# A change to a kernel

A Trainium2 kernel in raw Bass. Each change is traced through the code before it is run; then its result is given, and at the end why.

## The inputs

From the reference program:

~~~python
kernel_name = 'mk_xattn_seq_d4_seqx_r4_67b0c2'
~~~

The reference program's inputs, by name, type and shape:

~~~text
x: float32 [32, 128, 1024]
ctx_4096: float32 [32, 128, 1024]
mask_Bx1x4096_ff1: float32 [32, 1, 1024]
L0_xattn_W_in: float32 [384, 128]
L0_xattn_b_in: float32 [384]
L0_xattn_W_out: float32 [128, 128]
L0_xattn_b_out: float32 [128]
L1_xattn_W_in: float32 [384, 128]
L1_xattn_b_in: float32 [384]
L1_xattn_W_out: float32 [128, 128]
L1_xattn_b_out: float32 [128]
L2_xattn_W1: float32 [6, 6]
L2_xattn_g1: float32 [6]
L2_xattn_b1: float32 [6]
L2_xattn_W2: float32 [3, 6]
L2_xattn_g2: float32 [3]
L2_xattn_b2: float32 [3]
L2_xattn_W3: float32 [1, 3]
L2_xattn_g3: float32 [1]
L2_xattn_b3: float32 [1]
L3_xattn_W_in: float32 [384, 128]
L3_xattn_b_in: float32 [384]
L3_xattn_W_out: float32 [128, 128]
L3_xattn_b_out: float32 [128]
~~~

## The kernel

This version passes the check below. Parts that the changes do not touch are left out, as marked.

~~~python
import itertools
from contextlib import ExitStack
import numpy as np
import concourse.bass as bass
from concourse import mybir
F32 = mybir.dt.float32
BF16 = mybir.dt.bfloat16
U16 = mybir.dt.uint16
ALU = mybir.AluOpType
ACT = mybir.ActivationFunctionType
AX = mybir.AxisListType
N, C, T = 32, 128, 1024
# ... lines 13 to 20 left out
LAYERS = 3
KEY_BUFS = 3
BPB = 2
# ... lines 24 to 26 left out
PAIRS = T // (2 * CHUNK)
BSTEPS = LAYERS * PAIRS
STEPS = BPB * BSTEPS
# ... lines 30 to 36 left out
SQUARE_AT, SPLIT_AT, MASK_AT = 5, 17, 20
# ... lines 38 to 42 left out
LOW_AT, TABLE_AT, HIGH_AT, OWN_AT = 4, 5, 11, 12
LOW_OUT_AT, LOW_IN_AT = 5, 6
HOT_AT, FETCH_AT, SELECT_AT = 8, 10, 12
APART_AT, R2_AT, YX_AT, ABS_AT, RATIO_AT, ANGLE_AT, TURN_AT, SPH_AT = 34, 36, 39, 41, 42, 44, 46, 47
TAIL = SPH_AT + 1
GROUPS = 32
NF = NT * GROUPS
# ... lines 50 to 53 left out
def real(i, r, per):
    return not isinstance(i, int) or 0 <= i * per + r < BODY * per
def uses_of_step(i, s):
    uses = []
    u, w = s // BSTEPS, s // PAIRS
    if real(i, s, STEPS):
        for h in XX_AT.get(s % BSTEPS, ()):
            if real(i, u + 1, BPB):
                uses.append(("xx", u + 1, h))
        part = s % PAIRS - 2
        if part >= 0 and real(i, w + 1, PASSES):
            uses.append((PARTS[part][0], w + 1, PARTS[part][1]))
    r = s - LAG_O
    if real(i, r, STEPS) and r % 4 == 3:
# ... lines 68 to 96 left out
def at_least(i, count, before):
    return max(count, before) if isinstance(i, int) else count
def flat(ap):
    return ap.rearrange("p a b -> p (a b)")
START = 1
# ... lines 102 to 104 left out
def attention_and_neighbours(nc, dram, keep):
    with ExitStack() as es:
# ... lines 107 to 111 left out
        def sem(name):
            counts.append(es.enter_context(nc.semaphore(name)))
            return counts[-1]
# ... lines 115 to 118 left out
        neg3 = sb("neg3", [3, 1])
# ... lines 120 to 128 left out
        mask = sb("mask", [128, BPB, T])
# ... lines 130 to 133 left out
        mask_row = sb("mask_row", [3, BPB, T], BF16)
# ... lines 135 to 154 left out
        nbr_t = sb("nbr_t", [128, NF], U16)
        high_u = sb("high_u", [128, NF], U16)
        high = sb("high", [128, NF, 2], BF16)
        iota8 = sb("iota8", [128, 8], BF16)
        turns = sb("turns", [128, 2])
        oh_b = sb("oh_b", [128, NF, 8], BF16)
# ... lines 161 to 167 left out
        apart = sb("apart", [128, 3, NF])
        sqr = sb("sqr", [128, 3, NF])
        r2 = sb("r2", [128, 2, NF])
        r2m = sb("r2m", [128, 2, NF])
        root = sb("root", [128, 2, NF])
        good = sb("good", [128, 2, NF])
        degen = sb("degen", [128, 2, NF])
        yy = sb("yy", [128, 2, NF])
        xx = sb("xx", [128, 2, NF])
        big, ratio = sqr[:, 0:2, :], apart[:, 0:2, :]
        angle = sb("angle", [128, 2, NF])
        hot, ay, ax, flag, sph = low_all, r2, r2m, r2, angle
        turn, quarter, down_sign, left_sign, left_half = good, degen, yy, xx[:, 1, :], xx[:, 0, :]
# ... lines 181 to 190 left out
        mask_in = [sem(f"mask_in{u}") for u in range(BPB)]
# ... lines 192 to 199 left out
        mask_row_ready = sem("mask_row_ready")
        keys_in = [sem(f"keys_in{b}") for b in range(KEY_BUFS)]
        bias_ready = sem("bias_ready")
        scored = sem("scored")
# ... lines 204 to 225 left out
        low_step = sem("low_step")
        low_ready = sem("low_ready")
        high_pair = sem("high_pair")
        high_ready = sem("high_ready")
# ... lines 230 to 244 left out
        root_ready = sem("root_ready")
        degen_ready = sem("degen_ready")
        signs_ready = sem("signs_ready")
        yx_step = sem("yx_step")
        yx_ready = sem("yx_ready")
# ... lines 250 to 255 stand in the diff
        sph_ready = sem("sph_ready")
        sph_out = sem("sph_out")
        passed = sem("passed")
        CONSTS = [(ident, dram["ident"]), (pick3, dram["pick3"]), (ones3, dram["ones3"]),
                  (neg3, dram["neg3"]), (half_neg, dram["half_neg"]), (pow_half, dram["pow_half"]), (iota_p, dram["iota_p"]), (iota8, dram["iota8"]), (turns, dram["turns"])]
# ... lines 261 to 263 left out
        def landed(eng, arrivals, i, u):
            eng.wait_ge(arrivals[u % BPB], START + (i + u // BPB + 1) * 16)
# ... lines 266 to 275 left out
        def place(r):
            return (r // PAIRS) % LAYERS, r // BSTEPS
        def y_half(w):
            return w % 2
        def lagging(i, s, at):
            v, rest_of = divmod(s - BSTEPS - at, BSTEPS)
            return v if rest_of == 0 and real(i, v, BPB) else None
        def lagging_tile(i, s, at):
            v, rest_of = divmod(s - BSTEPS - at, BSTEPS)
            if rest_of % SPAN or not real(i, v, BPB):
                return None
            return v, rest_of // SPAN
        def alone(eng):
            eng.sem_inc(passed, 1)
        block = es.enter_context(nc.Block())
        @block.sync
        def _(sp):
            for u in range(BPB):
# ... lines 294 to 303 left out
                sp.dma_start(mask[:, u, :], dram["mask"][u].broadcast_to([128, T])).then_inc(mask_in[u], 16)
                sp.dma_start(xb[:, u, :], dram["x"][u]).then_inc(x_in[u], 16)
            def columns_out(i, ub):
                copied(sp, i, ("xx", ub, 0))
                alone(sp)
                copied(sp, i, ("xx", ub, 1))
                alone(sp)
                sp.wait_ge(table_ready, at_least(i, START + i * BPB + ub - 1, START))
                alone(sp)
                sp.dma_start(dram["half_norms"][i * BPB + ub], vrow[0:1, :]).then_inc(cols_out, 16)
                for c, row in enumerate((0, 2, 1)):
                    sp.dma_start(pts[:, ub % BPB, :].rearrange("p (t c) -> p t c", c=3)[:, :, c],
                                 dram["ctx"][i * BPB + ub][row].rearrange("(t p) -> p t", p=128), allow_slow_non_contiguous=True).then_inc(pts_in[ub % BPB], 16)
            def columns_in(i, ub):
                sp.wait_ge(cols_out, START + (i * BPB + ub + 1) * 16)
                alone(sp)
                sp.wait_ge(pd_copied, at_least(i, START + i * 2 * TILES + 2 * NT * (ub - 1), START))
                alone(sp)
                sp.dma_start(xcol[:, ub % BPB, :], dram["half_norms"][i * BPB + ub, 0].rearrange("(t p) -> p t", p=128), allow_slow_non_contiguous=True).then_inc(cols_in[ub % BPB], 16)
            def keys_of_heads(i, pair):
                w, part = pair // (PAIRS // 2), pair % (PAIRS // 2)
                copied(sp, i, ("k", w, part // 2))
                alone(sp)
                sp.wait_ge(scored, at_least(i, START + i * STEPS + 2 * (pair - KEY_BUFS + 1), START))
                alone(sp)
# ... lines 329 to 337 left out
            def more(i, v):
                return real(i, v + BPB, BPB)
            def step(i, s):
                if real(i, s, STEPS) and s % 2 == 0 and real(i, s // 2 + KEY_BUFS - 1, STEPS // 2):
                    keys_of_heads(i, s // 2 + KEY_BUFS - 1)
                ub = s // BSTEPS + 1
                if real(i, s, STEPS) and real(i, ub, BPB):
                    if s % BSTEPS == COLS_OUT_AT:
                        columns_out(i, ub)
                    if s % BSTEPS == COLS_IN_AT:
                        columns_in(i, ub)
                v = lagging(i, s, 0)
                if v is not None:
                    b = i * BPB + v
                    if more(i, v):
                        sp.wait_ge(pd_ready, START + i * 2 * TILES + 2 * NT * (v + 1))
                        alone(sp)
                        sp.dma_start(ctx[:, v % BPB, :], dram["ctx"][b + BPB]).then_inc(ctx_in[v % BPB], 16)
                    sp.wait_ge(applied[1], START + b + 1)
                    alone(sp)
                    sp.dma_start(dram["x2"][b], xb[:, v % BPB, :]).then_inc(x2_out[v % BPB], 16)
                v = lagging(i, s, 1)
                if v is not None and more(i, v):
                    landed(sp, x2_out, i, v)
                    alone(sp)
                    sp.dma_start(xb[:, v % BPB, :], dram["x"][i * BPB + v + BPB]).then_inc(x_in[v % BPB], 16)
                v = lagging(i, s, LOW_OUT_AT)
                if v is not None:
                    b = i * BPB + v
                    sp.wait_ge(topped, START + (b + 1) * NT)
                    alone(sp)
                    sp.dma_start(dram["nbr"][b], nbr[:, v % BPB, :, :].rearrange("p t k -> p (t k)")).then_inc(nbr_out, 16)
                    sp.wait_ge(low_ready, START + b + 1)
                    alone(sp)
# ... lines 372 to 374 left out
                v = lagging(i, s, 6)
                if v is not None:
                    b = i * BPB + v
                    sp.wait_ge(masked, START + b + 1)
                    alone(sp)
                    sp.dma_start(dram["y3"][b], y_b[:, y_half(LAYERS * v + 2), :]).then_inc(y3_out, 16)
                    if more(i, v):
                        sp.dma_start(mask[:, v % BPB, :], dram["mask"][b + BPB].broadcast_to([128, T])).then_inc(mask_in[v % BPB], 16)
                v = lagging(i, s, OWN_AT)
                if v is not None:
                    b = i * BPB + v
                    sp.wait_ge(apart_ready, START + b)
                    alone(sp)
# ... lines 388 to 391 left out
                v = lagging(i, s, SPH_AT)
                if v is not None:
# ... lines 394 to 396 left out
                    alone(sp)
# ... lines 398 to 402 left out
            alone(sp)
# ... lines 404 to 408 left out
        def _(pe):
# ... lines 410 to 414 left out
            def squares(i, ub, h):
                bank = claim(i, ("xx", ub, h))
                landed(pe, ctx_in, i, ub)
                pe.wait_ge(squared, START + i * BPB + ub + 1)
                pe.matmul(bank, half_neg[:, :], sq[:, h * HALF:(h + 1) * HALF], start=True, stop=True).then_inc(pj_ready, 1)
            def projection(i, name, pw, h):
                pu, pj = pw // LAYERS, pw % LAYERS
                landed(pe, ctx_in, i, pu)
# ... lines 423 to 452 left out
            def step(i, s):
                u, w, p = s // BSTEPS, s // PAIRS, s % PAIRS
                if real(i, s, STEPS):
                    bank = SC[:, s % 2, :]
                    if p == 0:
                        pe.wait_ge(mask_row_ready, START + i * BPB + u + 1)
                        copied(pe, i, ("v", w, 0))
                        copied(pe, i, ("v", w, 1))
                    pe.wait_ge(exped, at_least(i, START + i * STEPS + s - 1, START))
                    pe.wait_ge(keys_in[s // 2 % KEY_BUFS], START + (i * (STEPS // 2 // KEY_BUFS) + s // 2 // KEY_BUFS + 1) * 128)
                    toks = p * 2 * CHUNK
                    for ch in range(2):
                        here = slice(toks + ch * CHUNK, toks + (ch + 1) * CHUNK)
                        pe.matmul(bank[64 * ch:64 * ch + 64, :].rearrange("p (h k) -> p h k", h=H), ones3[:, 0:CHUNK],
                                  mask_row[:, u, here].unsqueeze(1).to_broadcast([3, H, CHUNK]), start=True, stop=False, skip_group_check=True)
# ... lines 468 to 472 left out
                    last.then_inc(scored, 1)
# ... lines 474 to 478 left out
                if real(i, s, STEPS) and s % SPAN < 2:
# ... lines 480 to 487 left out
                if real(i, r, STEPS):
# ... lines 489 to 494 left out
                if real(i, r, STEPS):
# ... lines 496 to 505 left out
                if real(i, r, STEPS) and r % 4 == 3:
                    projected(i, r)
                for e in range(2):
                    at = lagging_tile(i, s, FETCH_AT + e)
                    if at is not None:
# ... lines 511 to 518 left out
        def _(act):
            act.wait_ge(consts_in, START + 16 * NCONST)
            act.wait_ge(zeroed, START + 2)
            act.activation(k_bias[:, :], b_in[:, :, 1], ACT.Identity, scale=DH ** -0.5).then_inc(bias_ready, 1)
# ... lines 523 to 526 left out
            def square(i, ub, first):
                landed(act, ctx_in, i, ub)
                if not first:
                    act.wait_ge(pj_ready, START + use_count(i, ("xx", ub - 1, 1), 1))
                    act.wait_ge(dist_row_ready, START + i * BPB + ub)
                act.activation(sq[:, :], ctx[:, ub % BPB, :], ACT.Square).then_inc(squared, 1)
            def squares(i, ub, h):
                bank, free = produced(i, ("xx", ub, h))
                act.wait_ge(dist_row_ready, START + i * BPB + ub)
                act.wait_ge(cols_out, START + (i * BPB + ub) * 16)
                act.activation(vrow[:, h * HALF:(h + 1) * HALF], bank, ACT.Identity).then_inc(free, 1)
            def projection(i, name, pw, h):
                done = at_least(i, START + i * STEPS + PAIRS * (pw - 1), START)
                if name != "v":
                    act.wait_ge(scored, done)
                    bank, free = produced(i, (name, pw, h))
                    here = slice(h * HALF, (h + 1) * HALF)
                    if name == "q":
                        act.activation(q_t[:, pw % 2, here], bank, ACT.Identity, bias=b_in[:, pw % LAYERS, 0:1]).then_inc(free, 1)
                    else:
                        act.activation(k_t[:, pw % 2, here], bank, ACT.Identity, scale=DH ** -0.5, bias=k_bias[:, pw % LAYERS:pw % LAYERS + 1]).then_inc(free, 1)
# ... lines 548 to 550 left out
                for e in range(2):
                    src = bank[64 * e:64 * e + 64, :].rearrange("p (m d) -> p m d", d=DH)
                    dst = v_b[64 * e:64 * e + 64, pw % 2, 8 * h:8 * h + 8, :].rearrange("p m (g e d) -> p (m g) e d", g=4, e=2)[:, :, e, :]
                    last = act.activation(dst, src, ACT.Identity)
                last.then_inc(free, 1)
            def load_low(i, v, t):
                tile = (i * BPB + v) * NT + t
                act.wait_ge(low_out, START + (i * BPB + v + 1) * 64)
                act.wait_ge(fetched, at_least(i, START + 2 * (tile - 1), START))
                alone(act)
                act.dma_start(low_all[:, t % 2, :], dram["low"][i * BPB + v][t:t + 1].broadcast_to([128, GROUPS * 128])).then_inc(low_in[t % 2], 16)
            def step(i, s):
                u = s // BSTEPS
                if real(i, s, STEPS) and s % BSTEPS == SQUARE_AT and real(i, u + 1, BPB):
# ... lines 565 to 570 left out
                if real(i, s, STEPS) and s % SPAN < 2:
                    tt, h = s // SPAN, s % SPAN
                    act.wait_ge(pd_ready, START + i * 2 * TILES + 2 * tt + h + 1)
                    act.wait_ge(topped, at_least(i, START + i * TILES + tt - DIST_BUFS + 1, START))
                    if tt % NT == 0 and h == 0:
                        landed(act, cols_in, i, u)
                    act.activation(dist[:, tt % DIST_BUFS, h * HALF:(h + 1) * HALF], PD[:, :], ACT.Identity,
                                   bias=xcol[:, u, tt % NT:tt % NT + 1]).then_inc(pd_copied, 1)
                if real(i, s, STEPS):
                    act.wait_ge(maxed, START + i * STEPS + s + 1)
                    act.wait_ge(transposed, at_least(i, START + i * STEPS + s - 3, START))
                    act.wait_ge(recip_ready, at_least(i, START + i * STEPS + s - 1, START))
# ... lines 583 to 587 left out
                if real(i, r, STEPS):
                    act.wait_ge(transposed, START + i * STEPS + r + 1)
                    act.wait_ge(pv_ready, at_least(i, START + i * STEPS + r - 1, START))
                    act.activation(prob_t[:, r % 2, :], PT[:, :], ACT.Identity).then_inc(pt_ready, 1)
                r = s - LAG_PV
                if real(i, r, STEPS):
                    act.wait_ge(pv_ready, START + i * STEPS + r + 1)
                    if r % 4 == 0 and real(i, r - 8, STEPS):
                        act.wait_ge(pj_ready, START + use_count(i, ("y", (r - 8) // PAIRS, ((r - 8) % PAIRS) // 4), 1))
                    act.activation(o_t[:, (r // 4) % 2, (r % 4) * 128:(r % 4 + 1) * 128], OP[:, r % 2, :], ACT.Identity,
                                   bias=b_in[:, (r // PAIRS) % LAYERS, 2:3]).then_inc(o_ready, 1)
                r = s - LAG_LN
                if real(i, r, STEPS) and r % PAIRS == PAIRS - 1 and place(r)[0] < 2:
                    jj, uu = place(r)
                    act.wait_ge(rstd_ready, START + i * 2 * BPB + 2 * uu + jj + 1)
                    act.activation(xb[:, uu % BPB, :], y_b[:, y_half(r // PAIRS), :], ACT.Identity, scale=rstd[:, jj, 1:2], bias=rstd[:, jj, 2:3]).then_inc(applied[jj], 1)
                for e in range(2):
                    at = lagging_tile(i, s, FETCH_AT + e)
                    if at is not None:
                        tile = (i * BPB + at[0]) * NT + at[1]
                        act.wait_ge(fetched, START + 2 * tile + e + 1)
                        act.wait_ge(selected, at_least(i, START + tile - 1, START))
                        act.activation(picked[:, at[1] % 2, e * HALF_G:(e + 1) * HALF_G], G[:, 0:HALF_G], ACT.Identity).then_inc(picked_ready, 1)
                for t in range(2):
                    v = lagging(i, s, LOW_IN_AT + 2 * t)
                    if v is not None:
                        load_low(i, v, t)
                at = lagging_tile(i, s, SELECT_AT)
                if at is not None and at[1] + 2 < NT:
                    load_low(i, at[0], at[1] + 2)
                v = lagging(i, s, APART_AT + 1)
                if v is not None:
                    act.wait_ge(apart_ready, START + i * BPB + v + 1)
                    act.activation(sqr[:, :, :], apart[:, :, :], ACT.Square).then_inc(sqr_ready, 1)
                v = lagging(i, s, R2_AT + 2)
                if v is not None:
# ... lines 624 to 627 left out
                v = lagging(i, s, ABS_AT)
                if v is not None:
                    act.wait_ge(yx_ready, START + i * BPB + v + 1)
                    act.activation(ay[:, :, :], yy[:, :, :], ACT.Abs)
                    act.activation(ax[:, :, :], xx[:, :, :], ACT.Abs).then_inc(abs_ready, 1)
                v = lagging(i, s, ABS_AT + 1)
                if v is not None:
                    b = i * BPB + v
                    act.wait_ge(abs_ready, START + b + 1)
                    act.activation(down_sign[:, :, :], yy[:, :, :], ACT.Sign, scale=SIGN_SCALE, bias=turns[:, 0:1])
# ... lines 638 to 646 stand in the diff
                if v is not None:
                    act.wait_ge(ratio_ready, START + i * BPB + v + 1)
                    act.wait_ge(sph_out, START + (i * BPB + v) * 48)
                    act.activation(angle[:, :, :], ratio[:, :, :], ACT.Arctan).then_inc(angle_ready, 1)
            square(0, 0, True)
            for name, rel, h in FIRST_USES:
                if name == "xx":
# ... lines 654 to 658 left out
        def _(pool):
# ... lines 660 to 664 left out
            def split_row(i, ub, part, prior):
                row = dist_row[:, ub % BPB, :]
                if prior is None:
# ... lines 668 to 670 left out
                alone(pool)
                if part == 0:
                    copied(pool, i, ("xx", ub, 0))
                    copied(pool, i, ("xx", ub, 1))
                    if real(i, ub - BPB, BPB):
                        pool.wait_ge(pd_ready, START + i * 2 * TILES + 2 * NT * (ub - BPB + 1))
                    alone(pool)
                    last = pool.tensor_copy(row[0:96, :], vrow[0:96, :])
                if part == 1:
                    last = pool.tensor_tensor(rest[0:96, :], vrow[0:96, :], row[0:96, :], ALU.subtract)
# ... lines 681 to 684 left out
                if part == 4:
                    last = pool.tensor_tensor(rest[64:96, :], rest[64:96, :], row[64:96, :], ALU.subtract)
                if part == SPLITS:
                    pool.tensor_copy(row[64:96, :], rest[64:96, :]).then_inc(dist_row_ready, 1)
                    pool.wait_ge(dist_row_ready, START + i * BPB + ub + 1)
# ... lines 690 to 697 stand in the diff
                    pr = prob[:, r % 4, :].rearrange("p (h k) -> p h k", h=8)
                    pool.tensor_tensor(pr, pr, row_rec[:, r % 2, :].unsqueeze(2).to_broadcast([128, 8, CHUNK]), ALU.mult).then_inc(normed, 1)
                part = s % BSTEPS - SPLIT_AT
                if real(i, s, STEPS) and 0 <= part <= SPLITS and real(i, u + 1, BPB):
                    split_row(i, u + 1, part, START + i * STEPS + r + 1)
                r = s - LAG_Y
                if real(i, r, STEPS) and r % 4 == 3 and place(r)[0] < 2:
# ... lines 705 to 708 left out
                    if jj == 0:
                        landed(pool, x_in, i, uu)
# ... lines 711 to 714 left out
                if real(i, r, STEPS) and r % PAIRS == PAIRS - 1 and place(r)[0] < 2:
# ... lines 716 to 719 left out
                    alone(pool)
                    pool.tensor_scalar(rstd[:, jj, 0:1], moments[:, jj, 1:2], 1.0, EPS, ALU.mult, ALU.add).then_inc(pool_ln, 1)
                    pool.wait_ge(pool_ln, START + norm * 2 + 1)
                    pool.tensor_tensor(rstd[:, jj, 1:2], rstd[:, jj, 0:1], pow_half[:, :], ALU.pow).then_inc(pool_ln, 1)
                    pool.wait_ge(pool_ln, START + norm * 2 + 2)
                    alone(pool)
                    pool.tensor_scalar(rstd[:, jj, 2:3], moments[:, jj, 0:1], rstd[:, jj, 1:2], -1.0, ALU.mult, ALU.mult).then_inc(rstd_ready, 1)
# ... lines 727 to 732 stand in the diff
                features(i, s)
            def make_table(i, v):
                b = i * BPB + v
                n = 0
                def then(ins):
# ... lines 738 to 741 left out
                    alone(pool)
                pool.wait_ge(fetched, at_least(i, START + (b - 1) * 2 * NT, START))
                pool.wait_ge(pts_in[v % BPB], START + (i + v // BPB + 1) * 48)
                alone(pool)
                src, dst = pts[:, v % BPB, :], table[:, v % BPB, :, :]
                then(pool.tensor_copy(dst[:, 0, :], src))
                then(pool.tensor_tensor(left[:, 0, :], src, dst[:, 0, :], ALU.subtract))
                then(pool.tensor_copy(dst[:, 1, :], left[:, 0, :]))
                then(pool.tensor_tensor(left[:, 1, :], left[:, 0, :], dst[:, 1, :], ALU.subtract))
                pool.tensor_copy(dst[:, 2, :], left[:, 1, :]).then_inc(table_ready, 1)
            def select(i, v, t):
# ... lines 753 to 760 left out
                mine = oh_b[:, t * GROUPS:(t + 1) * GROUPS, :].unsqueeze(3).to_broadcast([128, GROUPS, 8, 3])
                if t == 0:
                    pool.wait_ge(high_ready, START + i * BPB + v + 1)
                pool.wait_ge(picked_ready, START + 2 * tile + 2)
                then(pool.tensor_tensor(view, view, mine, ALU.mult))
# ... lines 766 to 768 left out
            def features(i, s):
                v = lagging(i, s, APART_AT)
                if v is not None:
# ... lines 772 to 774 left out
                    pool.tensor_tensor(apart[:, :, :], rel[:, :, :, :].rearrange("p c t g -> p c (t g)"),
                                       own[:, :, :, :].rearrange("p c t g -> p c (t g)"), ALU.subtract).then_inc(apart_ready, 1)
                v = lagging(i, s, R2_AT)
                if v is not None:
# ... lines 779 to 784 left out
                    alone(pool)
                    pool.tensor_scalar(r2m[:, :, :], r2[:, :, :], TINY, None, ALU.max)
                    pool.tensor_scalar(good[:, :, :], r2[:, :, :], TINY, None, ALU.is_ge).then_inc(good_ready, 1)
                v = lagging(i, s, YX_AT)
                if v is not None:
                    b = i * BPB + v
                    pool.wait_ge(good_ready, START + b + 1)
                    alone(pool)
                    pool.tensor_scalar(degen[:, :, :], good[:, :, :], -1.0, 1.0, ALU.mult, ALU.add).then_inc(degen_ready, 1)
                    pool.tensor_tensor(yy[:, :, :], apart[:, 1:3, :], good[:, :, :], ALU.mult)
                    pool.wait_ge(root_ready, START + b + 1)
                    pool.tensor_tensor(xx[:, 0, :], root[:, 1, :], good[:, 0, :], ALU.mult)
                v = lagging(i, s, YX_AT + 1)
                if v is not None:
                    b = i * BPB + v
                    pool.tensor_tensor(xx[:, 1, :], apart[:, 0, :], good[:, 1, :], ALU.mult).then_inc(yx_step, 1)
                    pool.wait_ge(yx_step, START + b + 1)
                    pool.wait_ge(degen_ready, START + b + 1)
                    alone(pool)
                    pool.tensor_tensor(xx[:, :, :], xx[:, :, :], degen[:, :, :], ALU.add).then_inc(yx_ready, 1)
                v = lagging(i, s, ANGLE_AT)
                if v is not None:
# ... lines 807 to 813 stand in the diff
                    pool.tensor_tensor(angle[:, :, :], angle[:, :, :], turn[:, :, :], ALU.mult).then_inc(turn_step, 1)
                v = lagging(i, s, TURN_AT)
                if v is not None:
                    b = i * BPB + v
                    pool.wait_ge(turn_step, START + b * TURN_LINKS + 1)
                    alone(pool)
                    pool.tensor_tensor(angle[:, :, :], angle[:, :, :], quarter[:, :, :], ALU.add).then_inc(turn_step, 1)
                    pool.wait_ge(turn_step, START + b * TURN_LINKS + 2)
                    pool.tensor_tensor(angle[:, 1, :], angle[:, 1, :], left_sign[:, :], ALU.mult).then_inc(turn_step, 1)
                    pool.wait_ge(turn_step, START + b * TURN_LINKS + 3)
                    pool.tensor_tensor(angle[:, 1, :], angle[:, 1, :], left_half[:, :], ALU.add).then_inc(turn_step, 1)
                v = lagging(i, s, SPH_AT)
                if v is not None:
                    b = i * BPB + v
                    pool.wait_ge(turn_step, START + b * TURN_LINKS + 4)
                    alone(pool)
# ... lines 830 to 843 stand in the diff
                def counted_before(part, at):
                    first = i * TILES + new
                    ops = [op for group in TOP_PARTS[:part] + (" ".join(TOP_PARTS[part].split()[:at]),) for op in group.split()]
                    ops = sum(op[0] in "MR" and begun or op[0] in "mr" and ended for op in ops)
                    return ops if isinstance(i, int) and first == 0 else first * LINKS - 3 + ops
                def after(what):
                    for p, group in enumerate(TOP_PARTS):
                        if what in group.split():
                            dve.wait_ge(top_step, START + counted_before(p, group.split().index(what) + 1))
                            alone(dve)
                for at, op in enumerate(TOP_PARTS[part].split()):
# ... lines 855 to 859 left out
                    if op == "M0":
                        dve.wait_ge(pd_copied, START + 2 * (i * TILES + tt) + 2)
                        alone(dve)
                    if op == "m2":
                        dve.wait_ge(top_step, START + counted_before(0, 0))
                        alone(dve)
# ... lines 866 to 873 left out
                    else:
                        if t == 0 and k == 0:
                            dve.wait_ge(nbr_out, at_least(i, START + (i * BPB + uu - 1) * 16, START))
                            alone(dve)
                        last = dve.max_index(nbr[:, uu % BPB, t, k * 8:(k + 1) * 8], best, row)
                        if op == "i3":
                            last.then_inc(topped, 1)
            def step(i, s):
                u = s // BSTEPS
                if real(i, s, STEPS):
# ... lines 884 to 891 stand in the diff
                    dve.wait_ge(normed, at_least(i, START + i * STEPS + r - 1, START))
                    dve.reciprocal(row_rec[:, r % 2, :], row_sum[:, r % 2, :]).then_inc(recip_ready, 1)
                r = s - LAG_Y
                if real(i, r, STEPS) and r % 4 == 3:
                    jj, uu = place(r)
# ... lines 897 to 907 left out
                    dve.scalar_tensor_tensor(y_b[:, y_half(r // PAIRS), half], PJ[:, use_parity(i, use), :], b_out[:, jj:jj + 1], mask[:, uu % BPB, half],
                                             ALU.add, ALU.mult).then_inc(pj_free[use_parity(i, use)], 1)
# ... lines 910 to 914 left out
                if real(i, r, STEPS) and r % PAIRS == PAIRS - 1 and place(r)[0] < 2:
# ... lines 916 to 921 left out
                    alone(dve)
                    dve.bn_aggr(moments[:, jj, :], stats[:, :, :]).then_inc(moments_ready, 1)
                r = s - LAG_TOP
                if real(i, r, STEPS) or real(i, r - SPAN, STEPS):
                    neighbours(i, r)
                v = lagging(i, s, LOW_AT)
                if v is not None:
                    indices(i, v)
                v = lagging(i, s, HIGH_AT)
                if v is not None:
                    b = i * BPB + v
                    dve.wait_ge(high_pair, START + b + 1)
                    dve.wait_ge(selected, START + b * NT)
                    wide = [128, NF, 4, 2]
                    dve.tensor_tensor(oh_b[:, :, :].rearrange("p n (m two) -> p n m two", two=2), high[:, :, :].unsqueeze(2).to_broadcast(wide),
                                      iota8[:, :].rearrange("p (m two) -> p m two", two=2).unsqueeze(1).to_broadcast(wide), ALU.is_equal).then_inc(high_ready, 1)
                at = lagging_tile(i, s, HOT_AT)
                if at is not None:
# ... lines 940 to 942 left out
                    alone(dve)
                    dve.tensor_scalar(hot[:, t % 2, :], low_all[:, t % 2, :], iota_p[:, 0:1], None, ALU.is_equal).then_inc(hot_ready, 1)
                v = lagging(i, s, RATIO_AT)
                if v is not None:
                    b = i * BPB + v
                    dve.wait_ge(abs_ready, START + b + 1)
                    dve.tensor_tensor(big[:, :, :], ax[:, :, :], ay[:, :, :], ALU.max).then_inc(big_step, 1)
                    dve.wait_ge(big_step, START + b + 1)
                    alone(dve)
# ... lines 952 to 959 stand in the diff
                def link(ins):
# ... lines 961 to 967 stand in the diff
                here = nbr[:, v % BPB, :, :].rearrange("p t k -> p (t k)")
                dve.tensor_scalar(low_u[:, :], here, 127, None, ALU.bitwise_and)
# ... lines 970 to 978 stand in the diff
LOADS = (0, 4, 12, 20, K)
PARTS_S = 4
SHARE = N * NT // PARTS_S
BN_ROW = (("W1", 36), ("W2", 18), ("W3", 3), ("g1", 6), ("g2", 3), ("g3", 1), ("b1", 6), ("b2", 3), ("b3", 1))
BN_TABLES = (N, ROWS, 3, 128)
BANKS = 7
SERIAL = ["weights"] + [f"{what}{n}" for n in (1, 2, 3) for what in ("local", "mean", "spread", "var_sum", "var", "inv", "gain")]
def batch_norms(nc, dram, keep):
    att = keep["att"]
    with ExitStack() as es:
# ... lines 989 to 992 left out
        def sem(name):
            return es.enter_context(nc.semaphore(name))
        S = sb("sph_rows", [128, 4, K, NF])
# ... lines 996 to 1134 left out
        def _(pool):
            pool.memset(minus_half[:, :], -0.5).then_inc(plink, 1)
            pool.wait_ge(plink, 1)
            for n, (rows, width) in enumerate(((ROWS, 2), (ROWS, 1), (128, 1))):
                wait(pool, f"var{n + 1}")
                pool.tensor_scalar(var_eps[0:rows, 0:width], var[0:rows, 0:width], 1.0, EPS, ALU.mult, ALU.add).then_inc(plink, 1)
# ... lines 1141 to 1143 left out
        def _(act):
            wait(act, "gain1")
            for x in range(PIECES + 3):
                if x < PIECES:
                    if x >= 3:
                        act.wait_ge(z2_ready, x - 2)
                    for half in range(2):
                        act.wait_ge(z1_ready, 2 * PIECES + 2 * x + half + 1)
                        act.activation(h1[:, x % 3, half, :], Z[0:ROWS, 2 * (x % 2) + half, :], ACT.Identity, scale=gain[0][0:ROWS, half:half + 1],
                                       bias=shift[0][0:ROWS, half:half + 1]).then_inc(u1_ready, 1)
                w = x - 3
                if w >= 0:
                    act.wait_ge(z2_seen, w + 1)
                    act.activation(piece(w), Z[0:ROWS, 4 + w % 3, :], ACT.Identity).then_inc(z2_kept, 1)
            wait(act, "gain2")
            for m in range(PAIRS_K + 2):
                if m < PAIRS_K:
                    act.activation(pair(m), pair(m), ACT.Identity, scale=gain[1][0:ROWS, 0:1], bias=shift[1][0:ROWS, 0:1]).then_inc(u2_ready, 1)
                w = m - 2
                if w >= 0:
                    act.wait_ge(z3_ready, w + 1)
                    act.activation(kept(w), Z[:, w % BANKS, :], ACT.Identity).then_inc(z3_kept, 1)
# ... lines 1166 to 1168 left out
            for x in range(PARTS_S):
                mine = att[:, x * SHARE:(x + 1) * SHARE, 0:K].rearrange("p (b t) k -> p b t k", t=NT)
                share = SHARE // NT
                act.activation(mine, by_row[:, x * share:(x + 1) * share], ACT.Identity, scale=gain[2][:, 0:1],
# ... lines 1173 to 1178 left out
        def _(dve):
            n = 0
            def link(ins):
                nonlocal n
                n += 1
                ins.then_inc(dlink, 1)
                dve.wait_ge(dlink, n)
            link(dve.memset(L3[:, :, :, :], 0.0))
            dve.wait_ge(par_in, 16 * 2)
            link(dve.tensor_reduce(w1s[:, :], w1[:, :, 3:6], AX.X, ALU.add))
            link(dve.tensor_tensor(v1[:, :, :], w1[:, :, 0:3], w1[:, :, 3:6], ALU.add))
            link(dve.scalar_tensor_tensor(v1[:, :, :], w1s[:, :].unsqueeze(2).to_broadcast([128, 6, 3]), -1.0 / 3.0, v1[:, :, :], ALU.mult, ALU.add))
            def own_block(dst, spread, src):
                wide = list(spread.shape)
                mine = chan
                for _ in range(len(wide) - 2):
                    mine = mine.unsqueeze(1)
                link(dve.tensor_tensor(spread, src, mine.to_broadcast(wide), ALU.mult))
                link(dve.tensor_reduce(dst, spread, AX.X, ALU.add))
# ... lines 1198 to 1205 left out
            dve.tensor_tensor(L1[:, :, :, :].rearrange("p h j b -> p (h j) b"), delta.unsqueeze(1).to_broadcast(wide),
                              v1c[:, :].unsqueeze(2).to_broadcast(wide), ALU.mult)
            wide = [ROWS, 3, N]
            for half in range(2):
                dve.tensor_tensor(L2[:, half, :, :], delta.unsqueeze(1).to_broadcast(wide),
                                  w2c[:, :, half].unsqueeze(2).to_broadcast(wide), ALU.mult)
            for q in range(4):
                last = dve.tensor_scalar(L3[:, q, q, :], delta, w3c[:, 0:1], None, ALU.mult)
# ... lines 1214 to 1217 left out
            def norm(which, st, rows, width, g, b):
# ... lines 1219 to 1225 left out
                link(dve.tensor_copy(mean[at], SUM[0:rows, 0:width]))
                link(dve.tensor_tensor(off[at], mv[0:rows, 0:width, 0], mean[at], ALU.subtract))
                link(dve.tensor_tensor(off[at], off[at], off[at], ALU.mult))
# ... lines 1229 to 1236 left out
            for x in range(PIECES + 3):
# ... lines 1238 to 1241 left out
                if x < PIECES:
                    dve.wait_ge(u1_ready, 2 * x + 2)
                    u1 = h1[:, x % 3, :, :].rearrange("p h c -> p (h c)")
                    dve.scalar_tensor_tensor(u1, u1, SLOPE, u1, ALU.mult, ALU.max).then_inc(h1_ready, 1)
            norm(2, st2, ROWS, 1, g2c[:, :], b2c[:, :])
            for m in range(PAIRS_K + 2):
                if m < PAIRS_K:
                    dve.wait_ge(u2_ready, m + 1)
                    dve.scalar_tensor_tensor(pair(m), pair(m), SLOPE, pair(m), ALU.mult, ALU.max).then_inc(h2_ready, 1)
# ... lines 1251 to 1258 left out
            for x in range(PARTS_S):
# ... lines 1260 to 1263 left out
                dve.tensor_tensor(att[:, own, 0:K], att[:, own, 0:K], top[:, own].unsqueeze(2).to_broadcast(wide), ALU.subtract).then_inc(lowered, 1)
# ... lines 1265 to 1272 left out
def neighbour_sum(nc, dram, keep):
    with ExitStack() as es:
# ... lines 1275 to 1279 left out
        def sem(name):
            counts.append(es.enter_context(nc.semaphore(name)))
            return counts[-1]
# ... lines 1283 to 1448 left out
        def _(act):
            def weights(b):
                act.wait_ge(at_ready, START + b(1))
                act.activation(at_n[:, :].rearrange("p (n k) -> p n k", k=KP), keep["att"][:, bass.ds(b(NT), NT), :],
                               ACT.Identity).then_inc(copied_in, 1)
            def normalise(b, u):
                act.wait_ge(rstd_ready, START + b(1, 1))
                act.activation(y[:, u, :], y[:, u, :], ACT.Identity, scale=rstd[:, 1:2], bias=rstd[:, 2:3]).then_inc(normed, 1)
            def body(i, u):
# ... lines 1458 to 1461 left out
                act.activation(x2_t[:, u, :, :].rearrange("p t c -> p (t c)"), flat(XT[:, :, :]), ACT.Identity).then_inc(xt_copied, 1)
                for x in range(2 * NT):
# ... lines 1464 to 1469 left out
                    act.activation(dst, src, ACT.Identity).then_inc(dense_copied, 1)
# ... lines 1471 to 1478 left out
        def _(pool):
            start_counts(pool, counts)
            def split_weights(b, u, read_before):
# ... lines 1482 to 1498 left out
                pool.tensor_copy(parts[:, 2], rest[:, 1, :].unsqueeze(2).to_broadcast(wide)).then_inc(at3_ready, 1)
                pool.wait_ge(at3_ready, START + b(1, 1))
            def inverse_deviation(b):
# ... lines 1502 to 1504 left out
                pool.tensor_scalar(rstd[:, 0:1], moments[:, 1:2], 1.0, EPS, ALU.mult, ALU.add).then_inc(pool_ln, 1)
# ... lines 1506 to 1510 left out
                pool.tensor_scalar(rstd[:, 2:3], moments[:, 0:1], rstd[:, 1:2], -1.0, ALU.mult, ALU.mult).then_inc(rstd_ready, 1)
# ... lines 1512 to 1527 left out
        def _(dve):
            dve.wait_ge(consts_in, START + 16 * len(CONSTS))
            def indices(b, u, j):
                n = 0
                def link(ins):
                    nonlocal n
                    n += 1
                    ins.then_inc(dstep, 1)
                    dve.wait_ge(dstep, START + b(D_STEPS, n))
# ... lines 1537 to 1549 left out
            def spread(b, i, u, t):
# ... lines 1551 to 1553 left out
                dve.tensor_tensor(oh_a[:, t % 2, :, :].rearrange("p g (a two) -> p g a two", two=2),
                                  lo2[:, u, t, :, :].unsqueeze(2).to_broadcast(wide),
                                  iota[:, :].rearrange("p (a two) -> p a two", two=2).unsqueeze(1).to_broadcast(wide), ALU.is_equal).then_inc(oh_ready, 1)
            def one_hot_blocks(b):
                wide = [128, 2 * QG, 4, 2]
                dve.tensor_tensor(oh_m[:, :, :, :].rearrange("p h c (m two) -> p (h c) m two", two=2),
                                  hi2[:, :, :, :].rearrange("p h c two -> p (h c) two").unsqueeze(2).to_broadcast(wide),
                                  iota_m[:, :].rearrange("p (m two) -> p m two", two=2).unsqueeze(1).to_broadcast(wide), ALU.is_equal).then_inc(oh_m_ready, 1)
# ... lines 1562 to 1654 left out
def kernel(**inputs):
# ... lines 1656 to 1678 left out
    dram["sph"] = [nc.dram_tensor(f"sph_scratch{c}", (N, 128, NF), F32, kind="Internal").ap() for c in range(3)]
# ... lines 1680 to 1685 left out
~~~

## The check

Each version is built for the chip and then run in the instruction-level simulator with its race detector on. The run must end, and the outputs must be finite and agree with the reference within bounds. A version can fail by a data race, a semaphore race, a deadlock, NaN or inf, wrong values, a read of memory that it has not written, or a refusal by the build. The simulator fills memory that was never written with NaN and refuses most reads of bytes that still belong to an earlier tile.

## Change 1, to the kernel above

~~~diff
--- before.py
+++ after.py
@@ -250,6 +250,9 @@
         abs_ready = sem("abs_ready")
         big_step = sem("big_step")
         least_ready = sem("least_ready")
+        excess_ready = sem("excess_ready")
+        flag_ready = sem("flag_ready")
+        high_bits_out = sem("high_bits_out")
         ratio_ready = sem("ratio_ready")
         angle_ready = sem("angle_ready")
         turn_step = sem("turn_step")
@@ -638,9 +641,9 @@
                     act.activation(left_sign[:, :], xx[:, 1, :], ACT.Sign, scale=SIGN_SCALE, bias=turns[:, 0:1]).then_inc(signs_ready, 1)
                     act.wait_ge(signs_ready, START + b + 1)
                     act.activation(left_half[:, :], left_sign[:, :], ACT.Identity, scale=-float(np.pi / 2), bias=turns[:, 1:2])
-                v = lagging(i, s, RATIO_AT + 2)
-                if v is not None:
-                    act.wait_ge(least_ready, START + i * BPB + v + 1)
+                v = lagging(i, s, ANGLE_AT + 1)
+                if v is not None:
+                    act.wait_ge(flag_ready, START + i * BPB + v + 1)
                     act.activation(turn[:, :, :], flag[:, :, :], ACT.Identity, scale=-2.0, bias=1.0)
                     act.activation(quarter[:, :, :], flag[:, :, :], ACT.Identity, scale=float(np.pi / 2))
                 v = lagging(i, s, ANGLE_AT)
@@ -690,8 +693,15 @@
                     return
                 last.then_inc(pool_split, 1)
                 pool.wait_ge(pool_split, START + (i * BPB + ub) * SPLITS + part + 1)
+            def mask_rows(i, ub):
+                landed(pool, mask_in, i, ub)
+                pool.wait_ge(scored, at_least(i, START + i * STEPS + BSTEPS * (ub - 1), START))
+                alone(pool)
+                pool.tensor_scalar(mask_row[:, ub % BPB, :], mask[0:3, ub % BPB, :], 0.0, neg3[:, 0:1], ALU.is_le, ALU.mult).then_inc(mask_row_ready, 1)
             def step(i, s):
                 u = s // BSTEPS
+                if real(i, s, STEPS) and s % BSTEPS == MASK_AT - 6 and real(i, u + 1, BPB):
+                    mask_rows(i, u + 1)
                 r = s - LAG_SUM
                 if real(i, r, STEPS):
                     pool.wait_ge(recip_ready, START + i * STEPS + r + 1)
@@ -727,6 +737,11 @@
                 v = lagging(i, s, TABLE_AT)
                 if v is not None:
                     make_table(i, v)
+                v = lagging(i, s, TABLE_AT + 2)
+                if v is not None:
+                    pool.wait_ge(high_bits_out, START + i * BPB + v + 1)
+                    pool.wait_ge(high_ready, START + i * BPB + v)
+                    pool.tensor_copy(high[:, :, :], high_u[:, :].unsqueeze(2).to_broadcast([128, NF, 2])).then_inc(high_pair, 1)
                 at = lagging_tile(i, s, SELECT_AT)
                 if at is not None:
                     select(i, at[0], at[1])
@@ -807,7 +822,11 @@
                     b = i * BPB + v
                     pool.wait_ge(least_ready, START + b + 1)
                     pool.tensor_tensor(ratio[:, :, :], ratio[:, :, :], big[:, :, :], ALU.mult).then_inc(ratio_ready, 1)
-                v = lagging(i, s, ANGLE_AT + 1)
+                    pool.tensor_tensor(flag[:, :, :], ay[:, :, :], ax[:, :, :], ALU.subtract).then_inc(excess_ready, 1)
+                    pool.wait_ge(excess_ready, START + b + 1)
+                    alone(pool)
+                    pool.tensor_scalar(flag[:, :, :], flag[:, :, :], 0.0, None, ALU.is_gt).then_inc(flag_ready, 1)
+                v = lagging(i, s, TURN_AT)
                 if v is not None:
                     b = i * BPB + v
                     pool.wait_ge(angle_ready, START + b + 1)
@@ -830,14 +849,11 @@
                     pool.tensor_tensor(sph[:, :, :], angle[:, :, :], down_sign[:, :, :], ALU.mult).then_inc(sph_ready, 1)
             for part in range(SPLITS + 1):
                 split_row(0, 0, part, None)
+            mask_rows(0, 0)
             all_steps(pool, step)
         @block.vector
         def _(dve):
             dve.wait_ge(consts_in, START + 16 * NCONST)
-            def mask_rows(i, ub):
-                landed(dve, mask_in, i, ub)
-                dve.wait_ge(scored, at_least(i, START + i * STEPS + BSTEPS * (ub - 1), START))
-                dve.tensor_scalar(mask_row[:, ub % BPB, :], mask[0:3, ub % BPB, :], 0.0, neg3[:, 0:1], ALU.is_le, ALU.mult).then_inc(mask_row_ready, 1)
             def neighbours(i, r):
                 new, part = r // SPAN, r % SPAN
                 begun, ended = real(i, r, STEPS), real(i, r - SPAN, STEPS)
@@ -884,8 +900,6 @@
                     dve.wait_ge(scored, START + i * STEPS + s + 1)
                     dve.tensor_reduce(row_max[:, s % 2, :], SC[:, s % 2, :].rearrange("p (h k) -> p h k", h=8), AX.X, ALU.max,
                                       negate=True).then_inc(maxed, 1)
-                if real(i, s, STEPS) and s % BSTEPS == MASK_AT and real(i, u + 1, BPB):
-                    mask_rows(i, u + 1)
                 r = s - LAG_SUM
                 if real(i, r, STEPS):
                     dve.wait_ge(exped, START + i * STEPS + r + 1)
@@ -952,8 +966,7 @@
                     dve.reciprocal(big[:, :, :], big[:, :, :])
                 v = lagging(i, s, RATIO_AT + 1)
                 if v is not None:
-                    dve.tensor_tensor(ratio[:, :, :], ax[:, :, :], ay[:, :, :], ALU.min)
-                    dve.tensor_tensor(flag[:, :, :], ay[:, :, :], ax[:, :, :], ALU.is_gt).then_inc(least_ready, 1)
+                    dve.tensor_tensor(ratio[:, :, :], ax[:, :, :], ay[:, :, :], ALU.min).then_inc(least_ready, 1)
             def indices(i, v):
                 b = i * BPB + v
                 n = 0
@@ -961,7 +974,7 @@
                     nonlocal n
                     n += 1
                     ins.then_inc(low_step, 1)
-                    dve.wait_ge(low_step, START + b * 2 + n)
+                    dve.wait_ge(low_step, START + b + n)
                     alone(dve)
                 dve.wait_ge(topped, START + (b + 1) * NT)
                 alone(dve)
@@ -970,9 +983,8 @@
                 link(dve.transpose(nbr_t[:, :], here))
                 dve.wait_ge(low_out, START + b * 64)
                 dve.tensor_copy(low[:, :, :].rearrange("p t k -> p (t k)"), low_u[:, :]).then_inc(low_ready, 1)
-                link(dve.tensor_scalar(high_u[:, :], nbr_t[:, :], 7, None, ALU.logical_shift_right))
-                dve.tensor_copy(high[:, :, :], high_u[:, :].unsqueeze(2).to_broadcast([128, NF, 2])).then_inc(high_pair, 1)
-            mask_rows(0, 0)
+                dve.wait_ge(high_pair, START + b)
+                dve.tensor_scalar(high_u[:, :], nbr_t[:, :], 7, None, ALU.logical_shift_right).then_inc(high_bits_out, 1)
             all_steps(dve, step)
 SLOPE = 0.2
 ROWS, PIECES = 3 * N, 2 * K
~~~

### Trace

**Step 1. The hunks.**
- Semaphores: `excess_ready`, `flag_ready`, `high_bits_out` are added.
- ACT: the block writing `turn` and `quarter` moves from `RATIO_AT + 2` to `ANGLE_AT + 1`, and waits on `flag_ready` instead of `least_ready`.
- Pool: `mask_rows` arrives, with a call at `MASK_AT - 6`. It touches `mask`, `neg3`, `mask_row`, `mask_row_ready`.
- Pool: at `TABLE_AT + 2` it copies `high_u` to `high` and increments `high_pair`.
- Pool: after the ratio product it makes `flag` with a subtract and an `is_gt`. The product with `turn` moves from `ANGLE_AT + 1` to `TURN_AT`.
- Pool gets `mask_rows(0, 0)`. DVE loses it and its step call.
- DVE: `flag` goes, and `least_ready` moves onto the min.
- DVE `indices`: the `low_step` stride goes 2 to 1, the `high` copy goes, and a `high_pair` wait and `high_bits_out` come in.

**Step 2. The new semaphores.** `sem()` appends each to `counts`, as for the others, so they share the `START` offset with their neighbours. Apart from that offset, each has one incrementing engine: Pool for `excess_ready` and `flag_ready`, DVE for `high_bits_out`. Each rises by 1 per batch. The total semaphore number cannot be formed from the printed lines.

**Step 3. `mask_rows` on Pool.** The score bank is split as 64 rows and 8 heads over 512 columns, so CHUNK is 64, PAIRS 8, BSTEPS 24, STEPS 48. For ub = 1 the call falls at step 14 with `scored` floor START + 48i, clamped in the static body. For ub = 2 it falls at step 38 with floor START + 48i + 24, which is the last score that reads slot 0. The slot is therefore free before it is rewritten.

Can the mask be late at step 14? SP reloads it at offset 6 of the following block, after `masked` reaches START + b + 1. Pool then needs it eight steps later, and the printed wait does not need any later Pool work. The reload in turn must follow Pool's read of `mask`. PE waits on `mask_row_ready` before the batch's scores, and the masked output follows those scores, so the chain reaches SP. `is_le` and `mult` with a [3,1] pointer in SBUF do not touch PSUM. Whether Pool has waited on `consts_in` before `neg3` is in left-out lines 660 to 664, so that point stays open.

**Step 4. `high_u` and `high`.** Batch b on DVE: transpose with one link, wait START + b + 1, which matches one increment per batch. Then `wait_ge(high_pair, START + b)` means Pool's copy of b-1 is done before `high_u` is overwritten. Pool waits `high_bits_out` at START + b + 1, then `high_ready` at START + b, so the one-hot reader of b-1 is done with `high`. DVE at `HIGH_AT` waits `high_pair` at START + b + 1.

Is there a cycle? Pool acts at offset 7, DVE produces at offset 4 and consumes at 11. For b = 0 both lower waits are at START, already met. No cycle appears here.

**Step 5. `flag` on Pool.** `ay` and `flag` are both `r2`, and `ax` is `r2m`. Could Pool's in-place subtract overwrite `ay` while DVE still reads it? DVE reads it in the max and then in the min. The min increments `least_ready`, and Pool waits for that before the product and the subtract. The max and the reciprocal are earlier in DVE's strict FIFO, and the reciprocal reads only `big`. The second Pool op waits on `excess_ready`. A difference above 0 gives the same truth as `ay > ax` for ordinary finite values. Those accesses are ordered.

**Step 6. `turn` and `quarter`.** `turn` is `good` and `quarter` is `degen`. ACT per batch, in step order:
- offset 44: `wait_ge(ratio_ready, ...)`, `activation(angle, ratio, Arctan).then_inc(angle_ready, 1)`.
- offset 45: `wait_ge(flag_ready, ...)`, then the writes to `turn` and `quarter`, neither carrying a `then_inc`.

Before the change the writes also came at offset 44, and the `RATIO_AT + 2` block stands in the text before the `ANGLE_AT` block. `angle_ready` therefore followed both writes. Now it precedes them.

Pool at offset 46: `pool.wait_ge(angle_ready, START + b + 1)`, then `tensor_tensor(angle, angle, turn, mult)`. That wait is met by the Arctan of offset 44. Which line orders Pool's read of `turn` after ACT's write at 45? None in this block does.

**Step 7. Does another wait cover it?** During the main steps Pool waits on `recip_ready` for r = s - LAG_SUM, which reaches back to ACT's exp of step r. Covering the write at offset 45 would take an exp from step 46 or later, so only a lag of 0 would serve; the value of LAG_SUM is left out. The last batch settles it without that value. For local v = 1, offset 46 is s = 24 + 24 + 46 = 94, past the 48 real steps. In the last steps of the final tail there is no exp, no reciprocal and no tile selection left. Pool's waits there are `least_ready`, `excess_ready`, `angle_ready` and its own `turn_step`, and none follows ACT's offset-45 writes.

**Step 8. Following the last batch.** Pool at 44 increments `ratio_ready`, then `excess_ready`, then `flag_ready`. ACT runs Arctan on `ratio_ready` and increments `angle_ready`. From there ACT writes `turn` and `quarter`, while Pool, with `angle_ready` met, reads `turn` and soon `quarter` after `turn_step`. The two engines are independent processors, as the Trainium skill's architecture page says, and only a semaphore orders them. The `quarter` read at `TURN_AT` waits only on Pool's own `turn_step`, so it has the same gap. If Pool is quick, `turn` still holds the old `good` mask, a finite value, so wrong values could follow as well.

**Step 9. Weighing.** Mask, `high` and `flag` handovers hold on the printed lines, apart from the unseen `consts_in` wait on Pool. The missing order between ACT's writes of `turn`/`quarter` and Pool's reads exists on every schedule of the last batch. The race detector should report it before any output comparison. No deadlock was found, since every wait in this chain has an earlier producer. The forecast is a data race on `good`/`degen` between ACT and Pool.

Verdict before the run: it fails with a data race (chance of passing: 4 in 100).

### Result

The version failed with a data race.

~~~text
RaceCondition: Single-core race (core 0)
READ(good) without proper synchronization with prior op WRITE(good) which is Activation instruction #881, but this READ is only synchronized with Activation instructions through #877.
Prior Instruction I-13724 : ACT Activation wait:S[flag_ready]>=R[Activation_tmp_12857] out=[dt.float32@good_set:[[512, 128], [1, 512]]] in=[dt.float32@r2_set:[[512, 128], [1, 512]], 1, -2, 0] func=ActivationFunctionType.Identity 
Current Instruction I-16923 :  PL TensorTensor wait:S[angle_ready]>=R[Pool_tmp_16458] out=[dt.float32@angle_set:[[512, 128], [1, 512]]] in=[dt.float32@angle_set:[[512, 128], [1, 512]], dt.float32@good_set:[[512, 128], [1, 512]]] op=AluOpType.mult  update:S[turn_step]++1
~~~

## Trying a fix

Steps 6 to 8 found it. Write #881, I-13724 on ACT behind `flag_ready`, fills `good` (`turn`); Pool's read I-16923 waits on `angle_ready` and is synchronized with ACT only through #877. The repair must signal `angle_ready` after both writes, so its increment moves onto the `quarter` activation, covering that read too.

~~~diff
--- before.py
+++ after.py
@@ -646,10 +646,10 @@
                     act.wait_ge(flag_ready, START + i * BPB + v + 1)
                     act.activation(turn[:, :, :], flag[:, :, :], ACT.Identity, scale=-2.0, bias=1.0)
-                    act.activation(quarter[:, :, :], flag[:, :, :], ACT.Identity, scale=float(np.pi / 2))
+                    act.activation(quarter[:, :, :], flag[:, :, :], ACT.Identity, scale=float(np.pi / 2)).then_inc(angle_ready, 1)
                 v = lagging(i, s, ANGLE_AT)
                 if v is not None:
                     act.wait_ge(ratio_ready, START + i * BPB + v + 1)
                     act.wait_ge(sph_out, START + (i * BPB + v) * 48)
-                    act.activation(angle[:, :, :], ratio[:, :, :], ACT.Arctan).then_inc(angle_ready, 1)
+                    act.activation(angle[:, :, :], ratio[:, :, :], ACT.Arctan)
             square(0, 0, True)
             for name, rel, h in FIRST_USES:
~~~

One increment per batch remains, at offset 45, behind Arctan and both writes in ACT's order. Pool waits for it at offset 46, so `angle`, `turn` and `quarter` are covered, and so is ACT's read of `flag` before Pool rewrites `r2`. ACT needs only `flag_ready` from offset 44, so no cycle appears. The remaining risk is another fault in the moved mask or `high` work, or an earlier wait on `angle_ready` in a left-out line. Chance of passing: 88 in 100.

The patched version passed the check.

The run confirms that the race on `good` is gone, and the check found no other fault behind it; the patched version was not run on a chip. The try says that the repair must signal `angle_ready` after both writes; a separate semaphore raised after them, with a wait on Pool before the product, would order the reads as well. The patch cures the fault: `angle_ready` still rises once per batch, now after Arctan and both writes, ahead of the product that reads them. It gives up Arctan's own signal, though the product, the printed reader, needs `turn` as well. The left-out lines remain the reservation that the forecast named.

## Why change 1 failed

The rule is in the code and in the Trainium skill's architecture overview: engines run in parallel and are ordered only by semaphores. It follows that on an engine with a FIFO queue a semaphore raised by a compute instruction covers that engine's compute up to its increment, and nothing later. Before the change both writes stood ahead of Arctan on ACT's queue. A chip would be harmed too: Pool could multiply by the old `good` mask (not run).

The trace in hindsight. The forecast was right. Step 6 decided it. Step 7's list of waits, "`least_ready`, `excess_ready`, `angle_ready` and its own `turn_step`", fits the last offsets but not the whole tail past step 48: `good_ready` and `root_ready` are waited on at 24 + 24 + 39 = 87, and tile selection for v = 1 only begins at 24 + 24 + 12 = 60. `LAG_SUM` is left out, and the step rightly turns to the last batch, which does not need it. Steps 7 and 8 set the race in the last batch; the message does not say which batch. Step 3 left Pool's `consts_in` wait open in left-out lines; the patched version passed with the `mask_rows` move unchanged, so the checker found no fault there.

To carry over. When a block of writes without its own increment is moved on one engine, find the later increment that used to cover it and check that it, or another increment that the reader waits for, still comes after the writes, for every reader on another engine.
